# A change to a kernel

A Trainium2 kernel in Tile. Each change is traced through the code before it is run; then its result is given, and at the end why.

## The inputs

The reference program's inputs, by name, type and shape:

~~~text
x: float32 [16, 128, 32, 32]
L0_conv_w_qkv: float32 [1536, 128]
L0_conv_b_qkv: float32 [1536]
L0_conv_w_out: float32 [128, 512]
L0_conv_b_out: float32 [128]
L1_conv_w1: float32 [128, 128, 3, 3]
L1_conv_w2: float32 [128, 128, 3, 3]
L1_conv_gamma1: float32 [128]
L1_conv_beta1: float32 [128]
L1_conv_gamma2: float32 [128]
L1_conv_beta2: float32 [128]
~~~

## The kernel

This version passes the check below. Parts that the changes do not touch are left out, as marked.

~~~python
from contextlib import ExitStack, nullcontext
import concourse.bass as bass
import concourse.tile as tile
from concourse import bass_isa, mybir
from concourse.bass import ts
from concourse.masks import make_identity
from concourse._compat import with_exitstack
F32 = mybir.dt.float32
BF16 = mybir.dt.bfloat16
AF = mybir.ActivationFunctionType
ALU = mybir.AluOpType
AX = mybir.AxisListType
PSUM = bass.MemoryType.PSUM
NH = 4
A_LEVELS = 15.0
W_LEVELS = 7.0
BN_EPS = 1e-5
ALPHA_EPS = 1e-12
MAGIC = 12582912.0
FACTOR = 24.0
SUM_LIMIT = 1e20
SUM_RATIO = 8.0
def general_attention(nc, tc, xt, wqkv_sb, bqkv_sb, bv_bc, wo_sb, bo_sb, ident):
    P = 128
    B = len(xt)
    C, N = xt[0].shape
    HALF = 512
    NHF = N // HALF
    NCH = N // P
    IPH = HALF // P
    qscale = float(C) ** -0.5
    with ExitStack() as ph:
        pool = lambda name, bufs, **kw: ph.enter_context(tc.tile_pool(name=name, bufs=bufs, **kw))
# ... lines 34 to 39 left out
        ps_s = pool("ps_s", 2, space=PSUM)
        ps_t = pool("ps_t", 2, space=PSUM)
        ps_m = pool("ps_m", 2, space=PSUM)
        qk, vs, ots, pts = {}, {}, {}, {}
        def project_qk(b, h, part):
            which, hf = divmod(part, NHF)
            if part == 0:
                qk[b, h] = [
                    qkp.tile([P, N], F32, tag=f"qk{w}", name=f"qk{w}_{b}_{h}") for w in range(2)
                ]
            ps = ps_m.tile([P, HALF], F32, tag="mm", name=f"psqk_{b}_{h}_{part}")
# ... lines 51 to 59 left out
        def project_v(b, j):
            if j == 0:
                vs[b] = vp.tile([P, NCH, NH * P], F32, tag="v", name=f"v_{b}")
            ps = ps_m.tile([P, NH * P], F32, tag="mm", name=f"psv_{b}_{j}")
            nc.tensor.matmul(
                ps,
                lhsT=xt[b][:, ts(j, P)],
                rhs=wqkv_sb[:, 2].rearrange("p h o -> p (h o)"),
                start=True,
                stop=True,
            )
            nc.vector.tensor_tensor(vs[b][:, j, :], ps, bv_bc, ALU.add)
        def softmax(b, h, c):
            q, k = qk[b, h]
            ps = ps_s.tile([P, N], F32, tag="s", name=f"pss_{b}_{h}_{c}")
# ... lines 75 to 82 left out
            nmax = smp.tile([P, 1], F32, tag="nmax", name=f"nmax_{b}_{h}_{c}")
            nc.vector.tensor_reduce(nmax, ps, AX.X, ALU.max, negate=True)
            e = ep.tile([P, N], F32, tag="e", name=f"e_{b}_{h}_{c}")
            rsum = smp.tile([P, 1], F32, tag="rsum", name=f"rsum_{b}_{h}_{c}")
            nc.scalar.activation(e, ps, AF.Exp, bias=nmax, accum_out=rsum)
            rinv = smp.tile([P, 1], F32, tag="rinv", name=f"rinv_{b}_{h}_{c}")
# ... lines 89 to 91 left out
        def transpose(b, h, c, e):
            hf, i = divmod(c, IPH)
            if i == 0:
                pts[b, h, hf] = ptp.tile([P, NCH, HALF], F32, tag="pt", name=f"pt_{b}_{h}_{hf}")
            pt = pts[b, h, hf]
            for g in range(NCH // 4):
                ps = ps_t.tile([P, 4, P], F32, tag="t", name=f"pst_{b}_{h}_{c}_{g}")
# ... lines 99 to 105 left out
        def attend(b, h, hf):
            if (h, hf) == (0, 0):
                ots[b] = otp.tile([P, NH, N], F32, tag="ot", name=f"ot_{b}")
            pt = pts.pop((b, h, hf))
            ps = ps_m.tile([P, HALF], F32, tag="mm", name=f"psa_{b}_{h}_{hf}")
            for j in range(NCH):
# ... lines 112 to 117 left out
                )
            nc.scalar.copy(ots[b][:, h, ts(hf, HALF)], ps)
        def project_out(b, hf):
            ps = ps_m.tile([P, HALF], F32, tag="mm", name=f"pso_{b}_{hf}")
            for h in range(NH):
                nc.tensor.matmul(
                    ps,
                    lhsT=wo_sb[:, h, :],
                    rhs=ots[b][:, h, ts(hf, HALF)],
                    start=(h == 0),
                    stop=(h == NH - 1),
                )
            dst = xt[b][:, ts(hf, HALF)]
            nc.vector.scalar_tensor_tensor(dst, ps, bo_sb, dst, ALU.add, ALU.add)
        later = {}
        def at(step, fn, *args):
            later.setdefault(step, []).append((fn, args))
        for part in range(2 * NHF):
            project_qk(0, 0, part)
        for j in range(NCH):
            project_v(0, j)
        heads = [(b, h) for b in range(B) for h in range(NH)]
        n_steps = len(heads) * NCH
        step = 0
        while step < n_steps or later:
            if step < n_steps:
                hi, c = divmod(step, NCH)
                b, h = heads[hi]
                e = softmax(b, h, c)
                at(step + 2, transpose, b, h, c, e)
                if c % IPH == IPH - 1:
                    at(step + 3, attend, b, h, c // IPH)
                if (h, c) == (NH - 1, NCH - 1):
                    for hf in range(NHF):
                        at(step + 4 + hf, project_out, b, hf)
                if hi + 1 < len(heads) and c % 2 == 0:
                    project_qk(*heads[hi + 1], c // 2)
                if h == NH - 1 and b + 1 < B:
                    project_v(b + 1, c)
            for fn, args in later.pop(step, ()):
                fn(*args)
            step += 1
def fast_path(
    nc, tc, x, xturned, wqk, wvo, bo, bnp, x1d, y1d, out, bo_sb, bnp_sb, quad, wq, sc, flag, conv_weights,
    constants,
):
    P = 128
    B, C, N = x.shape
    HALF = 512
    NHF = N // HALF
    NCH = N // P
    Q = 32
    W = 32
    H = N // W
    NTAP = 9
    RPH = HALF // W
    NPAD = 3
    qscale = float(C) ** -0.5
    outer = ExitStack()
    keep = outer.enter_context(tc.tile_pool(name="keep", bufs=1))
    padp = outer.enter_context(tc.tile_pool(name="pad", bufs=1))
    qtp = outer.enter_context(tc.tile_pool(name="qt", bufs=2))
    sums = keep.tile([P, B * NH, N // Q], F32, name="sums")
    ones = sums[:, 0 : 2 * P // (N // Q), :].rearrange("p g k -> p (g k)")
    nc.gpsimd.memset(ones, 1.0)
    STATS = nc.vector.BN_STATS_DIM
    early = [keep.tile([P, (B - 1) * NHF, STATS], F32, name=f"early{n}") for n in range(2)]
    late = [
        keep.tile([P, 3 + 3 * STATS], F32, name=f"late{n}") for n in range(2)
# ... lines 187 to 189 left out
    AWAY = range(2, B - 1)
    ys = [None if b in AWAY else keep.tile([P, N], F32, name=f"y{b}") for b in range(B)]
    pads = []
    for i in range(NPAD):
        t = padp.tile([P, H + 2, W + 2], BF16, name=f"pad{i}")
        nc.gpsimd.memset(t, 0.0)
        pads.append(t)
    def quantize(b, src, scale, bias, r0=0, r1=H):
        cut = slice(r0 * W, r1 * W)
        t = qtp.tile([P, (r1 - r0) * W], F32, tag="qt", name="qt")
        if b == B - 1 and scale == A_LEVELS and r1 == H:
            nc.vector.tensor_scalar(t, src[:, cut], scale, 0.0, ALU.mult, ALU.max)
        else:
            nc.scalar.activation(t, src[:, cut], AF.Relu, bias=bias, scale=scale)
        nc.vector.tensor_scalar(t, t, A_LEVELS, MAGIC, ALU.min, ALU.add)
        into = pads[b % NPAD][:, r0 + 1 : r1 + 1, 1 : W + 1]
        t = t.rearrange("p (h w) -> p h w", w=W)
        if b == B - 1:
            return nc.vector.tensor_scalar(into, t, MAGIC, FACTOR, ALU.subtract, ALU.mult)
        return nc.vector.tensor_scalar(into, t, MAGIC, None, ALU.subtract)
    def place(n, b, i):
        if b < B - 1:
            return early[n][:, b * NHF + i, :]
        k = 3 + i * STATS
        return late[n][:, k : k + STATS]
    def gather(n):
        nc.vector.bn_aggr(late[n][:, 1:3], early[n].rearrange("p g s -> p (g s)"))
        nc.vector.tensor_scalar(
            late[n][:, 2:3], late[n][:, 2:3], float((B - 1) * N), None, ALU.mult
        )
    def conv(pool, tag, b, n, r, rows=RPH, group=None, after=None):
        ps = pool.tile([P, rows, W], F32, tag=tag, name=f"psc{n}_{b}_{r}")
        for tap in range(NTAP):
            dy, dx = divmod(tap, 3)
            last = nc.tensor.matmul(
                ps,
                lhsT=wq[n][:, tap, :],
# ... lines 227 to 230 left out
        ps = ps.rearrange("p h w -> p (h w)")
        if group is not None:
            with tc.issue_after(after) if after else nullcontext():
                nc.vector.bn_stats(place(n, b, group), ps)
        nc.scalar.copy(ys[b][:, r * W : (r + rows) * W], ps)
        return last
    def statistics(b, n):
        for hf in range(NHF):
            last = nc.vector.bn_stats(place(n, b, hf), ys[b][:, ts(hf, HALF)])
        return last
    gs = keep.tile([P, 2], F32, name="gs")
    be = keep.tile([P, 2], F32, name="be")
    eps = keep.tile([P, 1], F32, name="eps")
    STEP = 128.0
    cleared = nc.gpsimd.memset(eps, BN_EPS)
    down = keep.tile([P, 1], F32, name="down")
    nc.gpsimd.memset(down, -STEP)
    ss = keep.tile([P, 2], F32, name="ss")
    def bn_constants():
        for n, mult in enumerate((A_LEVELS, 1.0)):
            over = 1.0 / FACTOR if n == 0 else 1.0
            gamma, beta = bnp_sb[:, 2 * n : 2 * n + 1], bnp_sb[:, 2 * n + 1 : 2 * n + 2]
            nc.vector.tensor_scalar(gs[:, n : n + 1], gamma, sc[n], mult * over, ALU.mult, ALU.mult)
            shift = STEP if n == 0 else 0.0
            nc.vector.tensor_scalar(be[:, n : n + 1], beta, mult, shift, ALU.mult, ALU.add)
            nc.vector.tensor_scalar(ss[:, n : n + 1], sc[n], sc[n], over * over, ALU.mult, ALU.mult)
    def bn_params(n):
        new = lambda what: keep.tile([P, 1], F32, name=f"{what}{n}")
        mv = keep.tile([P, 2], F32, name=f"mv{n}")
# ... lines 260 to 276 left out
    ext = keep.tile([P, 2, B], F32, name="ext")
    def sums_range(b):
        flat = sums[:, b * NH : (b + 1) * NH, :].rearrange("p g k -> p (g k)")
        nc.vector.tensor_reduce(ext[:, 0, b : b + 1], flat, AX.X, ALU.min)
        nc.vector.tensor_reduce(ext[:, 1, b : b + 1], flat, AX.X, ALU.max)
    def check_sums():
        sums_range(B - 1)
        bad = keep.tile([P, 1], F32, name="bad")
        even = keep.tile([P, B], F32, name="even")
# ... lines 286 to 292 left out
        worst = keep.tile([P, 1], F32, name="worst")
        nc.gpsimd.partition_all_reduce(worst, bad, P, bass_isa.ReduceOp.max)
        return worst
    with ExitStack() as ph:
        pool = lambda name, bufs, **kw: ph.enter_context(tc.tile_pool(name=name, bufs=bufs, **kw))
        once = pool("once", 1)
        xp = pool("x", 2)
        up = pool("u", 2)
        xtp = pool("xt", 3)
        zp = pool("z", 1)
        pjp = pool("pj", 1)
        ep = pool("e", 3)
        esp = pool("es", 2)
# ... lines 306 to 309 left out
        accp = pool("acc", 2)
        stp = pool("stage", 1)
        ps_s = pool("ps_s", 3, space=PSUM)
        ps_a = pool("ps_a", 1, space=PSUM)
        ps_m = pool("ps_m", 1, space=PSUM)
        PH = P // 2
        TOP, BOTTOM = slice(0, PH), slice(PH, P)
        LANES = (TOP, BOTTOM)
        NK = NCH // 2
        xt, us, xts, es, sides, avs, psa, accs, evs = {}, {}, {}, {}, {}, {}, {}, {}, {}
        zs, pjs, vlast = {}, {}, []
        exps, sums_added, attended, quantized, pe = [], [], [], [], []
        stepped = []
        combined = {}
        heads = [(b, h) for b in range(B) for h in range(NH)]
        LAST = len(heads) - 1
        def product(out_, lhsT, rhs, start=True, stop=True):
            with tc.issue_after(pe[0]) if pe else nullcontext():
                done = nc.tensor.matmul(out_, lhsT=lhsT, rhs=rhs, start=start, stop=stop)
            pe[:] = [done.ins]
            return done
        lane = [0]
        def halves(out_, lhsT, rhs, start=True, stop=True):
            for t in (lane[0], 1 - lane[0]):
                done = product(out_[LANES[t]], lhsT(t), rhs, start, stop)
            return done
        def load(b, queue=nc.sync):
            xt[b] = xp.tile([P, N], F32, tag="x", name=f"x{b}")
            queue.dma_start(out=xt[b], in_=x[b])
        wqk_sb = once.tile([P, NH, 2 * P + 1], F32, tag="rows", name="wqk_sb")
        wvo_sb = once.tile([P, NH, 2 * P + 1], F32, tag="tiles", name="wvo_sb")
        xt[0] = xp.tile([P, N], F32, tag="x", name="x0")
        nc.sync.dma_start(out=wqk_sb[0 : P // 2, 0], in_=wqk[0 : P // 2, 0])
        nc.scalar.dma_start(out=wqk_sb[P // 2 :, 0], in_=wqk[P // 2 :, 0])
        for hf in range(NHF):
            for i, queue in enumerate((nc.sync, nc.scalar)):
                half = (ts(i, P // 2), ts(hf, HALF))
                queue.dma_start(out=xt[0][half], in_=x[0][half])
        def load_turned(b, j, queue=nc.sync):
            xts[b, j] = xtp.tile([P, 7, 2, PH], F32, tag="xt", name=f"xt_{b}_{j}")
            queue.dma_start(out=xts[b, j][:, 0:4], in_=xturned[b, j])
        def load_rest(behind):
            with tc.issue_after(behind):
                nc.scalar.dma_start(out=wqk_sb[:, 1:], in_=wqk[:, 1:])
                nc.scalar.dma_start(out=bo_sb, in_=bo)
                nc.scalar.dma_start(out=bnp_sb, in_=bnp)
                load_turned(0, 1)
                nc.sync.dma_start(out=wvo_sb, in_=wvo)
        def warm_up(n):
            for _ in range(n):
                product(unread, ones[:, 0:P], ones)
        at_sb = once.tile([P, NH, P], F32, name="at_sb")
        au_sb = once.tile([P, NH], F32, name="au_sb")
        bt_sb = once.tile([P, NH, P], F32, name="bt_sb")
        wb_sb = once.tile([P, 7, 2, PH], F32, name="wb_sb")
        bl_sb = once.tile([P, 2, P], F32, name="bl_sb")
        bo2_sb = once.tile([P, 1], F32, name="bo2_sb")
        def fold_a(h):
            wq_h, wk_h, bq_h = wqk_sb[:, h, 0:P], wqk_sb[:, h, P : 2 * P], wqk_sb[:, h, 2 * P :]
            if h == 0:
                ps = ps_m.tile([P, P], F32, tag="mm", name=f"ps_a_{h}")
                bias = ps_a.tile([P, 1], F32, tag="a1", name="ps_a_bias")
            else:
                ps = ps_s.tile([P, P + 1], F32, tag="s", name=f"ps_a_{h}")
                bias = ps[:, P:]
            product(ps[:, 0:P], wq_h, wk_h)
            product(bias, wk_h, bq_h)
            nc.vector.tensor_scalar(at_sb[:, h, :], ps[:, 0:P], qscale, None, ALU.mult)
            folded = nc.vector.tensor_scalar(au_sb[:, h : h + 1], bias, qscale, None, ALU.mult)
# ... lines 379 to 381 left out
        def differences(v):
            nc.vector.tensor_tensor(v[:, S2], v[:, S3], v[:, A22], ALU.subtract)
            nc.vector.tensor_tensor(
                v[:, S1 : S4 + 1],
                v[:, A11 : A12 + 1],
                v[:, S2 : S2 + 1].to_broadcast([P, 2, *v.shape[2:]]),
                ALU.add,
            )
        def turned_differences(b, j):
            v = xts[b, j]
            nc.vector.tensor_tensor(v[:, S3], v[:, S3], v[:, A11], ALU.subtract)
            differences(v)
        def fold_b():
            ps = ps_m.tile([P, NH, P], F32, tag="mm", name="ps_b")
            for h in range(NH):
                product(ps[:, h, :], wvo_sb[:, h, 0:P], wvo_sb[:, h, P : 2 * P])
            nc.scalar.copy(bt_sb, ps)
        def place_b():
            for a in range(2):
                nc.scalar.copy(
                    wb_sb[:, 2 * a : 2 * a + 2],
                    bt_sb[:, :, LANES[a]].rearrange("p (q c) o -> p c q o", c=2),
                )
            nc.vector.tensor_tensor(wb_sb[:, S3], wb_sb[:, S3], wb_sb[:, A11], ALU.subtract)
            differences(wb_sb)
            nc.scalar.copy(bl_sb, bt_sb[:, 2:4])
            nc.vector.tensor_tensor(
                bl_sb[:, 0, BOTTOM], bt_sb[:, 2, BOTTOM], bt_sb[:, 2, TOP], ALU.subtract
            )
        def fold_bo():
            ps = ps_s.tile([P, 1], F32, tag="s", name="ps_bo")
            for h in range(NH):
                product(
                    ps,
                    wvo_sb[:, h, P : 2 * P],
                    wvo_sb[:, h, 2 * P :],
                    start=(h == 0),
                    stop=(h == NH - 1),
                )
            nc.vector.tensor_tensor(bo2_sb, ps, bo_sb, ALU.add)
        def project_u(g, hf, ps=None):
            b, h = heads[g]
            if hf == 0:
                us[g] = up.tile([P, N], F32, tag="u", name=f"u_{g}")
            if ps is None:
                ps = ps_m.tile([P, HALF], F32, tag="mm", name=f"psu_{g}_{hf}")
# ... lines 428 to 435 left out
        A11, A12, S3, A22, S2, S1, S4 = range(7)
        B12, B11, B22, B21, T4, T3, T2 = range(7)
        T1 = B12
        def project_v(k, pool_, tag):
            b = B - 1
            ps = pool_.tile([P, 2, 2 * P], F32, tag=tag, name=f"psv_{k}")
# ... lines 442 to 444 left out
            if k == 0:
                vlast.append(zp.tile([P, NK, 7, 2, PH], F32, tag="z", name="vlast"))
# ... lines 447 to 452 left out
        def keys_of(b, h, k):
            if b == B - 1 and h >= 2:
                return vlast[0][:, k, :, h - 2]
            return xts[b, k // 2][:, :, k % 2]
        def score(ps, b, g, j, queries, cut=slice(0, HALF)):
            halves(ps[:, cut], lambda t: xt[b][:, ts(2 * j + t, PH)], us[g][:, queries])
        def mix(e):
            nc.vector.tensor_tensor(e[:, T3], e[:, B12], e[:, B22], ALU.add)
            nc.vector.tensor_tensor(
                e[:, T1 : T2 + 1 : T2 - T1], e[:, B12 : B11 + 1], e[:, B11 : T3 + 1 : T3 - B11], ALU.subtract
            )
            return nc.vector.tensor_tensor(e[:, T4], e[:, T2], e[:, B21], ALU.add)
        def scores(g, k):
            b, h = heads[g]
            e = es[g, k] = ep.tile([P, 7, HALF], F32, tag="e", name=f"e_{g}_{k}")
            tiles = ((0, 1), (1, 1), (0, 0), (1, 0))
            for i, (c, m) in enumerate(tiles[2:] + tiles[:2] if (g, k) == (0, 0) else tiles):
                ps = ps_s.tile([P, HALF], F32, tag="s", name=f"pss_{g}_{k}_{i}")
# ... lines 471 to 477 left out
            if k == 0:
                sides[g] = esp.tile([P, NHF, HALF], F32, tag="es", name=f"es_{g}")
# ... lines 480 to 482 left out
        def attend(g, k):
            b, h = heads[g]
            e, v = es.pop((g, k)), keys_of(b, h, k)
            if k == 0:
                psa[g] = [
                    ps_a.tile([P, HALF], F32, tag=f"a{i}", name=f"psa_{g}_{i}") for i in range(4)
# ... lines 489 to 504 left out
        def evacuate(g):
            evs[g] = [evp.tile([P, HALF], F32, tag=f"s{i}", name=f"ev_{g}_{i}") for i in range(4)]
            for to, ps in zip(evs[g], psa.pop(g)):
                nc.scalar.copy(to, ps)
        def combine(g, part):
            sa, sb, s3, sd = evs[g]
            if part == 0:
                y = avs[g, "y"] = evp.tile([P, HALF], F32, tag="y", name=f"y_{g}")
                nc.scalar.copy(y[TOP], s3[BOTTOM])
                nc.scalar.copy(y[BOTTOM], sd[TOP])
                nc.scalar.copy(sd[TOP], sd[BOTTOM])
                nc.vector.tensor_tensor(y, sa, y, ALU.add)
                return
            y = avs[g, "y"]
            if part == 1:
                nc.scalar.copy(s3[BOTTOM], y[TOP])
                nc.vector.tensor_tensor(y, y, s3, ALU.add)
            elif part == 2:
                nc.scalar.copy(sa[BOTTOM], y[BOTTOM])
                avs[g] = avp.tile([P, N], F32, tag="av", name=f"av_{g}")
                nc.vector.tensor_tensor(avs[g][:, HALF:], y, sd, ALU.add)
                nc.vector.tensor_tensor(avs[g][:, 0:HALF], sa, sb, ALU.add)
                evs.pop(g), avs.pop((g, "y"))
        def quadrant_sums(total):
            n = total.shape[1] // Q
            part = smp.tile([P, n], F32, tag=f"part{n}", name="part")
            nc.vector.tensor_reduce(
                part,
                total.rearrange("p (k c) -> p k c", c=Q),
                AX.X,
                ALU.add,
                apply_transpose=True,
            )
            return part
        def sum_up(g):
            with tc.issue_after(combined[g + 1, 0]) if g + 1 < LAST else nullcontext():
                sides[g] = quadrant_sums(sides[g].rearrange("p a n -> p (a n)"))
        def inverse_sums(g, part, cut):
            n = (cut.stop - cut.start) // Q
            rinv = sums[:, g, cut.start // Q : cut.stop // Q]
            if g == LAST:
                ps = ps_m.tile([P, n], F32, tag="mm", name=f"psr_{g}_{cut.start}")
                w = part.shape[1] // n
                for i in range(w):
                    product(ps, quad, part[:, ts(i, n)], start=(i == 0), stop=(i == w - 1))
                nc.vector.reciprocal(rinv, ps)
            else:
                side = smp.tile([Q, P // Q, n], F32, tag="side", name=f"side_{g}")
                for a in range(P // Q):
                    nc.vector.tensor_copy(side[:, a, :], part[ts(a, Q), :])
                total = smp.tile([Q, n], F32, tag="total", name=f"total_{g}")
                nc.vector.tensor_reduce(total, side.rearrange("p a k -> p k a"), AX.X, ALU.add)
                first, second = total[:, 0 : n // 2], total[:, n // 2 :]
                nc.vector.tensor_tensor(first, first, second, ALU.add)
                nc.vector.reciprocal(rinv[0:Q, :], total)
                for a in range(1, P // Q):
                    nc.vector.tensor_copy(rinv[ts(a, Q), :], rinv[0:Q, :])
            rb = rbp.tile([P, N], F32, tag="rb", name=f"rb_{g}")[:, cut]
            nc.vector.transpose(rb, rinv.unsqueeze(2).to_broadcast([P, n, Q]))
            return rb
        def normalise(g):
            b, h = heads[g]
            rb = inverse_sums(g, sides.pop(g), slice(0, N))
            av = avs.pop(g)
            if b == B - 1:
                nc.vector.tensor_tensor(av, av, rb, ALU.mult)
                if h < 2:
                    avs[g] = av
                    return
                nc.vector.tensor_tensor(accs[b], accs[b], av, ALU.add)
                nc.vector.scalar_tensor_tensor(accs[b], accs[b], bo2_sb, xt[b], ALU.add, ALU.add)
                return
            if h % 2 == 0:
                zs[b] = zp.tile([P, 7, HALF], F32, tag="z", name=f"z_{b}_{h}")
            z = zs[b]
# ... lines 580 to 585 left out
        def project_plain(g, m):
            b, h = heads[g]
            av = avs[g]
            ps = ps_m.tile([P, HALF], F32, tag="mm", name=f"pso_{g}_{m}")
            halves(ps, lambda t: bt_sb[:, h, LANES[t]], av[:, ts(m, HALF)])
            if h == 0:
                if m == 0:
                    accs[b] = accp.tile([P, N], F32, tag="acc", name=f"acc_{b}")
                nc.scalar.copy(accs[b][:, ts(m, HALF)], ps)
            else:
                half = accs[b][:, ts(m, HALF)]
                own = pjp.tile([P, HALF], F32, tag=("sa", "sb")[m], name=f"own_{m}")
                nc.scalar.copy(own, ps)
                nc.vector.tensor_tensor(half, half, own, ALU.add)
            if m:
                avs.pop(g)
        def project_out(b, pair, bank):
            z = zs[b]
            four = [
                [(0, A11, B11)],
                [(1, A22, T4), (0, A12, B21)],
                [(1, S2, T2), (0, S4, B22)],
                [(1, S1, T1)],
            ]
            four[3 * pair].append((1 - pair, S3, T3))
            ps = ps_m.tile([P, HALF], F32, tag="mm", name=f"pso_{b}_{pair}_{bank}")
            for t, weight, head in four[bank]:
                product(ps[LANES[t]], wb_sb[:, weight, pair], z[:, head])
            if (b, pair) not in pjs:
                names = ("sa", "sb", "s3", "sd", "y", "s2")
                pjs[b, pair] = [
                    pjp.tile([P, HALF], F32, tag=n, name=f"{n}_{b}_{pair}") for n in names
                ]
            sa, sb, s3, sd, y, s2 = pjs[b, pair]
            if bank == 0:
                if pair == 0:
                    nc.scalar.copy(sa, ps)
                    nc.scalar.copy(y[BOTTOM], ps[BOTTOM])
                else:
                    nc.scalar.copy(sa[TOP], ps[TOP])
            elif bank == 1:
                nc.scalar.copy(sb, ps)
            elif bank == 2:
                nc.scalar.copy(s3[TOP], ps[TOP])
                nc.scalar.copy(s2[TOP], ps[BOTTOM])
            else:
                nc.scalar.copy(sd[BOTTOM], ps[BOTTOM])
                nc.scalar.copy(sd[TOP], ps[BOTTOM])
                if pair == 1:
                    nc.scalar.copy(y[BOTTOM], ps[TOP])
        def gather_out(b, pair, part):
            sa, sb, s3, sd, y, s2 = pjs[b, pair]
            if part == 0:
                nc.vector.tensor_tensor(y[TOP], sa[TOP], s2[TOP], ALU.add)
            elif part == 1:
                with tc.issue_after(stepped[1]):
                    nc.scalar.copy(s3[BOTTOM], y[TOP])
                nc.vector.tensor_tensor(y, y, s3, ALU.add)
                with tc.issue_after(stepped[3]):
                    nc.scalar.copy(sa[BOTTOM], y[BOTTOM])
            else:
                pjs.pop((b, pair))
                for half, first, second in ((1, y, sd), (0, sa, sb)):
                    if pair == 0:
                        if half:
                            accs[b] = accp.tile([P, N], F32, tag="acc", name=f"acc_{b}")
                        to = accs[b][:, ts(half, HALF)]
                        nc.vector.tensor_tensor(to, first, second, ALU.add)
                    else:
                        to = accs[b][:, ts(half, HALF)]
                        nc.vector.tensor_tensor(first, first, second, ALU.add)
                        nc.vector.tensor_tensor(to, to, first, ALU.add)
                if pair:
                    nc.vector.scalar_tensor_tensor(accs[b], accs[b], bo2_sb, xt[b], ALU.add, ALU.add)
                    nc.sync.dma_start(out=x1d[b], in_=accs[b])
        GROUPS = [(0, HALF), (HALF, 3 * N // 4), (3 * N // 4, N)]
        FIRST_UNIT = [0, NCH, NCH + NCH // 2, 2 * NCH]
        units, totals = {}, {}
        def group_unit(u):
            i = max(k for k in range(len(GROUPS)) if FIRST_UNIT[k] <= u)
            wide = HALF // (GROUPS[i][1] - GROUPS[i][0])
            return i, [wide * (u - FIRST_UNIT[i]) + m for m in range(wide)]
        def score_unit(u):
            b, h = heads[LAST]
            if u % 4 == 0:
                units[u // 4] = ep.tile([P, 7, HALF], F32, tag="e", name=f"e_{LAST}_{u}")
            e = units[u // 4][:, u % 4]
            i, keys = group_unit(u)
            ps = ps_s.tile([P, HALF], F32, tag="s", name=f"pss_{LAST}_{u}")
            n = HALF // len(keys)
            for m, key in enumerate(keys):
                score(ps, b, LAST, key, slice(*GROUPS[i]), slice(m * n, (m + 1) * n))
            exps[:] = [nc.scalar.activation(e, ps, AF.Exp).ins]
        def attend_unit(u):
# ... lines 680 to 685 left out
            if u == FIRST_UNIT[i]:
                psa[LAST, i] = ps_a.tile([P, HALF], F32, tag=f"a{i}", name=f"psa_{LAST}_{i}")[:, 0:n]
            elif u == FIRST_UNIT[i] + 1:
                if i == 0:
                    sides[LAST] = esp.tile([P, NHF, HALF], F32, tag="es", name=f"es_{LAST}")
                elif i == 2:
                    avs[LAST] = avp.tile([P, N], F32, tag="av", name=f"av_{LAST}")
                totals[i] = sides[LAST][:, i] if i < 2 else avs[LAST][:, 0:HALF]
                nc.vector.tensor_tensor(totals[i], units[(u - 1) // 4][:, (u - 1) % 4], e, ALU.add)
            else:
                nc.vector.tensor_tensor(total, total, e, ALU.add)
            for m, key in enumerate(keys):
                c, k = divmod(key, NK)
                v = keys_of(b, h, k)
                attended[:] = [
                    halves(
                        psa[LAST, i],
                        lambda t: v[:, (A11, S3)[t] + c],
                        e[:, ts(m, n)],
                        start=(key == 0),
# ... lines 706 to 708 left out
            if final:
                avs[LAST, i] = psa[LAST, i]
                sides[LAST, i] = quadrant_sums(total)
            elif u + 1 == FIRST_UNIT[i + 1]:
                if i == 0:
                    avs["last"] = stp.tile([P, N], F32, tag="y", name=f"y_{LAST}")
                avs[LAST, i] = avs["last"][:, slice(*GROUPS[i])]
                nc.scalar.copy(avs[LAST, i], psa[LAST, i])
                sides[LAST, i] = quadrant_sums(total)
        def normalise_group(i):
            b, h = heads[LAST]
            x1 = accs[b]
            cut = slice(*GROUPS[i])
            rb = inverse_sums(LAST, sides.pop((LAST, i)), cut)
            nc.vector.tensor_tensor(rb, avs.pop((LAST, i)), rb, ALU.mult)
            nc.vector.tensor_tensor(x1[:, cut], x1[:, cut], rb, ALU.add)
            done = quantize(b, x1, A_LEVELS, 0.0, cut.start // W, cut.stop // W)
            quantized[:] = [done.ins]
            if i == len(GROUPS) - 1:
                nc.sync.dma_start(out=x1d[b], in_=x1)
        filters = once.tile([P, 6, 3, P], BF16, name="filters")
        taps1 = wq[0].rearrange("p (y x) o -> p y x o", x=3)
        D = H // 4
        PAIRS = ((1, 2), (3, 4), (0, 5))
# ... lines 733 to 749 left out
        def transform_rows(b):
            pad = pads[b % NPAD]
            works[b] = once.tile([P, 6, D, W + 2], BF16, tag="rows", name=f"rows_{b}")
# ... lines 753 to 756 left out
            t = once.tile([P, H + H // 2, row], BF16, tag="tiles", name=f"parts_{b}")
# ... lines 758 to 774 left out
        def rows_of(b, k):
            if k in (0, 5):
                ends = works[b][:, 0:2].rearrange("p k i w -> p (k i w)")
                return ends.rearrange("p (i r w) -> p i r w", r=2, w=W + 2)[:, :, k // 5]
            return works[b][:, k + 1]
        def rows_product(b, pair):
            ps = ps_m.tile([P, 2, D, W], F32, tag="mm", name=f"psw_{b}_{pair}")
# ... lines 782 to 790 left out
            if pair != 1:
                ms[b, pair] = qtp.tile([P, 2, 2, D * W], F32, tag="qt", name=f"m_{b}_{pair}")
# ... lines 793 to 795 left out
        def rows_output(b):
            inner, outer_ = ms.pop((b, 0)), ms.pop((b, 2))[:, 0]
            if b in AWAY:
                ys[b] = stp.tile([P, N], F32, tag="y", name=f"y_{b}")
            both = once.tile([P, 2, 2, D * W], F32, tag="tiles", name=f"both_{b}")
# ... lines 801 to 821 left out
        def first_statistics(b):
            statistics(b, 0)
            if b in AWAY:
                nc.sync.dma_start(out=y1d[b - AWAY.start], in_=ys[b])
        def first_conv(r, rows, group):
            with tc.issue_after(attended[0]):
                attended[:] = [conv(ps_s, "s", B - 1, 0, r, rows, group, quantized[0]).ins]
        def keep_clock():
            ps = ps_a.tile([P, HALF], F32, tag="a1", name="unread")
            flat = wq[0].rearrange("p t o -> p (t o)")
            with tc.issue_after(attended[0]):
                for _ in range(16):
                    nc.tensor.matmul(
                        ps, lhsT=wq[1][:, 0, :], rhs=flat[:, 0:HALF], start=True, stop=True
                    )
        def preload(table):
            last = units[2 * NCH // 4 - 1]
            nc.scalar.activation(keep.tile([P, 1], F32, name="unused"), last[:, 3, HALF - 1 :], table)
        def load_second():
            with tc.issue_after(exps[0]):
                load(1, nc.scalar)
        def late_bn_constants():
            with tc.issue_after(sums_added[0]):
                bn_constants()
        later = {}
        def at(step, half, fn, *args):
            later.setdefault(2 * step + half, []).append((fn, args))
        def run(step, half):
            for fn, args in later.pop(2 * step + half, ()):
                fn(*args)
        unread = ps_a.tile([P, 2 * P], F32, tag="a0", name="unread")
        warm_up(3)
        fold_a(0)
        for hf in range(NHF):
            warm_up(1)
            ps = ps_a.tile([P, HALF], F32, tag=f"a{2 + hf}", name=f"psu_0_{hf}")
# ... lines 858 to 872 left out
        for g in range(LAST):
            b, h = heads[g]
            end = (g + 1) * NK
            at(end + 1, 0, sum_up, g)
            at(end, 1, evacuate, g)
            at(end + 1, 0, combine, g, 0)
            at(end + 1, 1, combine, g, 1)
            at(end + 2, 0, combine, g, 2)
            if b < B - 1:
                at(end + (3 if h % 2 else 5), 0, normalise, g)
            elif g < LAST - 1:
                at(end + 3, 0, normalise, g)
            else:
                at(end + 2, 1, normalise, g)
            at(max(g * NK + 1, 2), 0, project_u, g + 1, 0)
            at(max(g * NK + 2, 3), 0, project_u, g + 1, 1)
            if b < B - 1 and h % 2:
                pair = h // 2
                when = ((5, 1), (6, 1), (7, 0), (7, 1))
                for (step, half), bank in zip(when, ((0, 2, 3, 1), (2, 0, 3, 1))[pair]):
                    at(end + step, half, project_out, b, pair, bank)
                at(end + 8, 0, gather_out, b, pair, 0)
                at(end + 8, 0, gather_out, b, pair, 1)
                at(end + 9, 0, gather_out, b, pair, 2)
            elif b == B - 1 and h < 2:
                for m, (step, half) in enumerate((((4, 1), (5, 1)), ((5, 0), (5, 1)))[h]):
                    at(end + step, half, project_plain, g, m)
            if h == NH - 1:
                at(end + 9, 1, lambda b: quantize(b, accs[b], A_LEVELS, 0.0), b)
                at(end + 10, 0, transform_rows, b)
                at(end + 10, 1, sums_range, b)
                for i in range(len(PAIRS)):
                    at(end + 11 + (i + 1) // 2, (i + 1) % 2, rows_product, b, i)
                at(end + 13, 1, rows_output, b)
                at(end + 14, 0, first_statistics, b)
                if b + 2 < B:
                    at(end + 9, 1, load, b + 2, nc.scalar)
            if h == 2 and b + 1 < B:
                at(end - 2, 0, load_turned, b + 1, 0)
                at(end + 2, 1, turned_differences, b + 1, 0)
                at(end + 3, 0, load_turned, b + 1, 1)
                at(end + 6, 1, turned_differences, b + 1, 1)
        for k, (step, half) in enumerate(((8, 0), (8, 1), (9, 1), (10, 1))):
            at(n_steps - 12 + step, half, project_v, k, *((ps_m, "mm") if k in (0, 3) else (ps_s, "s")))
        at(n_steps + 2, 1, gather, 0)
        for step in range(n_steps):
            g, k = divmod(step, NK)
            scores(g, k)
            run(step, 0)
            if step > 0:
                attend(*divmod(step - 1, NK))
            run(step, 1)
        n_units, lag, next_ = 2 * NCH, 4, 0
        for u in range(n_units):
# ... lines 927 to 954 left out
    with ExitStack() as ph:
        pool = lambda name, bufs, **kw: ph.enter_context(tc.tile_pool(name=name, bufs=bufs, **kw))
# ... lines 957 to 962 left out
        FILTERED = (3, 5, 7, 9, 11, 13)
        D = H // 2
        middle = padf.tile([P, 2, 3, P], BF16, name="middle")
        taps = wq[1].rearrange("p (y x) o -> p y x o", x=3)
        weights = (taps[:, 0], middle[:, 0], middle[:, 1], taps[:, 2])
        filtered_pads = [
            padf.tile([P, H + 2, W + 2], BF16, name=f"padf{i}") for i in range(2)
        ]
        def prepare(behind):
            with tc.issue_after(behind):
                for t in filtered_pads:
                    for edge in (
                        (slice(None), slice(0, H + 2, H + 1), slice(None)),
                        (slice(None), slice(1, H + 1), slice(0, W + 2, W + 1)),
                    ):
                        nc.vector.tensor_copy(t[edge], pads[1][edge])
                nc.vector.tensor_tensor(middle[:, 1], taps[:, 0], taps[:, 2], ALU.add)
                nc.vector.tensor_tensor(middle[:, 0], middle[:, 1], taps[:, 1], ALU.add)
                nc.vector.tensor_tensor(middle[:, 1], middle[:, 1], taps[:, 1], ALU.subtract)
        scale1, bias1 = bn_params(0)
        for lo, hi in ((0, 2), (2, 5), (5, len(AWAY))):
            back = resp.tile([P, hi - lo, N], F32, name=f"back{lo}")
# ... lines 985 to 987 left out
        x1 = resp.tile([P, B, N], F32, name="res")
        for some in (slice(0, B - 1), slice(B - 1, B)):
            nc.sync.dma_start(out=x1[:, some], in_=x1d[some].rearrange("b c n -> c b n"))
        def quantize2(b, r0=0, r1=H):
            pad = filtered_pads[FILTERED.index(b) % 2] if b in FILTERED else pads[b % NPAD]
            t = steps.tile([P, (r1 - r0) * W], BF16, tag="steps", name="steps")
# ... lines 994 to 1007 left out
            rows[b] = rowp.tile([P, 4, D, W + 2], BF16, tag="rows", name=f"rows2_{b}")
# ... lines 1009 to 1015 left out
        def filtered_conv(b):
            m = [None] * 4
            for k in (1, 2, 0, 3):
                m[k] = ps_c.tile([P, D, W], F32, tag="c", name=f"psf_{b}_{k}")
# ... lines 1020 to 1028 left out
            new = lambda what: sump.tile([P, D, W], F32, tag=what, name=f"{what}_{b}")
# ... lines 1030 to 1075 left out
def quantized_convs(nc, tc, xt, wq, sc, bnp_sb, out):
    P = 128
    B = len(xt)
    C, N = xt[0].shape
    HALF = 512
    NHF = N // HALF
    W = 32
    H = N // W
    NTAP = 9
    RPH = HALF // W
    with ExitStack() as ctx:
        const = ctx.enter_context(tc.tile_pool(name="bn", bufs=1))
        padp = ctx.enter_context(tc.tile_pool(name="pad", bufs=1))
        yp = ctx.enter_context(tc.tile_pool(name="y", bufs=1))
        tp = ctx.enter_context(tc.tile_pool(name="tmp", bufs=3))
        ps_c = ctx.enter_context(tc.tile_pool(name="ps_c", bufs=6, space=PSUM))
        pads = []
        for b in range(B):
            t = padp.tile([P, H + 2, W + 2], BF16, tag=f"pad{b}", name=f"pad{b}")
            nc.gpsimd.memset(t, 0.0)
            pads.append(t)
        def quantize(b, src, scale, bias):
            t = tp.tile([P, N], F32, tag="qt", name="qt")
            nc.scalar.activation(t, src, AF.Relu, bias=bias, scale=scale)
            nc.vector.tensor_scalar(t, t, A_LEVELS, MAGIC, ALU.min, ALU.add)
            nc.gpsimd.tensor_scalar(
                pads[b][:, 1 : H + 1, 1 : W + 1],
                t.rearrange("p (h w) -> p h w", w=W),
                MAGIC,
                1.0,
                ALU.subtract,
                ALU.mult,
            )
        def conv(b, n, stats):
            y = yp.tile([P, N], F32, tag=f"y{b}", name=f"y{n}_{b}")
            for hf in range(NHF):
                ps = ps_c.tile([P, RPH, W], F32, tag="c", name=f"psc{n}_{b}_{hf}")
# ... lines 1113 to 1126 left out
        def bn_params(n, stats, mult):
            new = lambda what: const.tile([P, 1], F32, name=f"{what}{n}")
            mv = const.tile([P, 2], F32, name=f"mv{n}")
# ... lines 1130 to 1150 left out
        stats = [
            const.tile([P, B * NHF, nc.vector.BN_STATS_DIM], F32, name=f"stats{n}") for n in range(2)
# ... lines 1153 to 1163 left out
        for b in range(B):
            t = tp.tile([P, N], F32, tag="ot", name="ot")
# ... lines 1166 to 1186 left out
):
    nc = tc.nc
    B, C, N = x.shape
    P = 128
    assert C == P
    NTAP = 9
    Q = 32
    NCH = N // P
    const = ctx.enter_context(tc.tile_pool(name="const", bufs=1))
    bo_sb = const.tile([P, 1], F32, name="bo_sb")
    bnp_sb = const.tile([P, 4], F32, name="bnp_sb")
    ident = const.tile([P, P], F32, name="ident")
    quad = const.tile([P, P], F32, name="quad")
    qrow = const.tile([P, Q], F32, name="qrow")
    def constants(after_pool, after_vector):
        with tc.issue_after(after_pool):
            make_identity(nc, ident)
        with tc.issue_after(after_vector):
            nc.vector.tensor_tensor(qrow, ident[:, 0:Q], ident[:, Q : 2 * Q], ALU.add)
            nc.vector.tensor_tensor(qrow, qrow, ident[:, 2 * Q : 3 * Q], ALU.add)
            nc.vector.tensor_tensor(qrow, qrow, ident[:, 3 * Q : 4 * Q], ALU.add)
            for a in range(P // Q):
                nc.vector.tensor_copy(quad[:, ts(a, Q)], qrow)
    wq, sc = [], []
    for n in range(2):
        wq.append(const.tile([P, NTAP, P], BF16, name=f"wq{n}"))
        sc.append(const.tile([P, 1], F32, name=f"s{n}"))
    def conv_weights(n, wp, behind):
        cw = (cw1, cw2)[n]
        raw = wp.tile([P, NTAP * P], F32, tag="raw", name=f"raw{n}")
        with tc.issue_after(behind):
            nc.scalar.dma_start(out=raw, in_=cw.rearrange("i t o -> i (t o)"))
        pmax = wp.tile([P, 1], F32, name=f"pmax{n}")
        nc.vector.tensor_reduce(pmax, raw, AX.X, ALU.max, apply_absolute_value=True)
        alpha = wp.tile([P, 1], F32, name=f"alpha{n}")
        nc.gpsimd.partition_all_reduce(alpha, pmax, P, bass_isa.ReduceOp.max)
        nc.vector.tensor_scalar(alpha, alpha, ALPHA_EPS, None, ALU.add)
        ralpha = wp.tile([P, 1], F32, name=f"ralpha{n}")
# ... lines 1225 to 1232 left out
    flag = const.tile([1, 1], mybir.dt.int32, name="flag")
# ... lines 1234 to 1238 left out
    with tc.If(rerun > 0):
        with tc.tile_pool(name="xres", bufs=1) as xres:
            xt = []
            for b in range(B):
                t = xres.tile([P, N], F32, tag=f"x{b}", name=f"xg{b}")
                nc.scalar.dma_start(out=t, in_=x[b])
                xt.append(t)
            with tc.tile_pool(name="gen", bufs=1) as gen:
                wqkv_sb = gen.tile([P, 3, NH, P], F32, name="wqkv_sb")
                nc.scalar.dma_start(out=wqkv_sb, in_=wqkvT)
                wo_sb = gen.tile([P, NH, P], F32, name="wo_sb")
                nc.scalar.dma_start(out=wo_sb, in_=wvo[:, :, P : 2 * P])
                bqkv_sb = gen.tile([P, 3, NH], F32, name="bqkv_sb")
                nc.scalar.dma_start(out=bqkv_sb, in_=bqkv)
                bv_bc = gen.tile([P, NH * P], F32, name="bv_bc")
                nc.scalar.dma_start(out=bv_bc, in_=bv.broadcast_to([P, NH * P]))
                general_attention(nc, tc, xt, wqkv_sb, bqkv_sb, bv_bc, wo_sb, bo_sb, ident)
            quantized_convs(nc, tc, xt, wq, sc, bnp_sb, out)
def kernel(
    x,
# ... lines 1259 to 1268 left out
):
# ... lines 1270 to 1299 left out
    nc = bacc.Bacc("TRN2", target_bir_lowering=False, num_devices=1)
    arrays, args = {}, []
    for name, a in laid.items():
        a = np.ascontiguousarray(a)
        arrays[f"in_{name}_dram"] = a
        args.append(
            nc.dram_tensor(
                f"in_{name}_dram", a.shape, mybir.dt.from_np(a.dtype), kind="ExternalInput"
            ).ap()
        )
    args.append(nc.dram_tensor("x1_dram", (b, c, h * w), F32, kind="Internal").ap())
    args.append(nc.dram_tensor("y1_dram", (13, c, h * w), F32, kind="Internal").ap())
    args.append(nc.dram_tensor("out_0_dram", (b, c, h * w), F32, kind="ExternalOutput").ap())
    with tile.TileContext(nc) as tc:
        attention_then_quantized_convs(tc, *args)
    r = run_bass_kernel_spmd(nc, [arrays], core_ids=[0])
    return r.results[0]["out_0_dram"].reshape(b, c, h, w)
~~~

## The check

Each version is built for the chip and then run in the instruction-level simulator with its race detector on. The run must end, and the outputs must be finite and agree with the reference within bounds. A version can fail by a data race, a semaphore race, a deadlock, NaN or inf, wrong values, a read of memory that it has not written, or a refusal by the build. The simulator fills memory that was never written with NaN and refuses most reads of bytes that still belong to an earlier tile. Tile gives a tile its slot at its first write; tiles of one tag take their slots in the order in which the code first writes them, while other ready work may be reordered; a deadlock over slots is found when the kernel is built.

## Change 1, to the kernel above

~~~diff
--- before.py
+++ after.py
@@ -187,7 +187,7 @@
     ]
     for n in range(2):
         nc.gpsimd.memset(late[n][:, 0:1], float((B - 1) * N))
-    AWAY = range(2, B - 1)
+    AWAY = range(0, B - 1)
     ys = [None if b in AWAY else keep.tile([P, N], F32, name=f"y{b}") for b in range(B)]
     pads = []
     for i in range(NPAD):
@@ -299,7 +299,7 @@
         xp = pool("x", 2)
         up = pool("u", 2)
         xtp = pool("xt", 3)
-        zp = pool("z", 1)
+        zp = pool("z", 2)
         pjp = pool("pj", 1)
         ep = pool("e", 3)
         esp = pool("es", 2)
@@ -307,7 +307,7 @@
         evp = pool("ev", 1)
         smp = pool("small", 4)
         rbp = pool("rb", 1)
-        accp = pool("acc", 2)
+        accp = pool("acc", 1)
         stp = pool("stage", 1)
         ps_s = pool("ps_s", 3, space=PSUM)
         ps_a = pool("ps_a", 1, space=PSUM)
@@ -575,54 +575,57 @@
                 nc.vector.scalar_tensor_tensor(accs[b], accs[b], bo2_sb, xt[b], ALU.add, ALU.add)
                 return
             if h % 2 == 0:
-                zs[b] = zp.tile([P, 7, HALF], F32, tag="z", name=f"z_{b}_{h}")
-            z = zs[b]
+                zs[b, h // 2] = zp.tile([P, 7, HALF], F32, tag="z", name=f"z_{b}_{h}")
+            z = zs[b, h // 2]
             for m in range(NHF):
                 nc.vector.tensor_tensor(
                     z[:, 2 * (h % 2) + 1 - m], av[:, ts(m, HALF)], rb[:, ts(m, HALF)], ALU.mult
                 )
             if h % 2:
                 mix(z)
+        W0, W1, W2 = slice(0, HALF), slice(0, HALF // 2), slice(HALF // 2, HALF)
         def project_plain(g, m):
             b, h = heads[g]
             av = avs[g]
-            ps = ps_m.tile([P, HALF], F32, tag="mm", name=f"pso_{g}_{m}")
+            pool_, tag = (ps_s, "s") if (h, m) == (1, 0) else (ps_m, "mm")
+            ps = pool_.tile([P, HALF], F32, tag=tag, name=f"pso_{g}_{m}")
             halves(ps, lambda t: bt_sb[:, h, LANES[t]], av[:, ts(m, HALF)])
             if h == 0:
                 if m == 0:
+                    avs["first"] = stp.tile([P, N], F32, tag="y", name=f"first_{b}")
+                nc.scalar.copy(avs["first"][:, ts(m, HALF)], ps)
+            else:
+                if m == 0:
                     accs[b] = accp.tile([P, N], F32, tag="acc", name=f"acc_{b}")
-                nc.scalar.copy(accs[b][:, ts(m, HALF)], ps)
-            else:
-                half = accs[b][:, ts(m, HALF)]
                 own = pjp.tile([P, HALF], F32, tag=("sa", "sb")[m], name=f"own_{m}")
                 nc.scalar.copy(own, ps)
-                nc.vector.tensor_tensor(half, half, own, ALU.add)
+                nc.vector.tensor_tensor(accs[b][:, ts(m, HALF)], avs["first"][:, ts(m, HALF)], own, ALU.add)
             if m:
                 avs.pop(g)
-        def project_out(b, pair, bank):
-            z = zs[b]
+        def project_out(b, bank):
             four = [
-                [(0, A11, B11)],
-                [(1, A22, T4), (0, A12, B21)],
-                [(1, S2, T2), (0, S4, B22)],
-                [(1, S1, T1)],
+                [(0, A11, B11, W0), (1, S3, T3, W1)],
+                [(1, A22, T4, W0), (0, A12, B21, W0)],
+                [(1, S2, T2, W0), (0, S4, B22, W0)],
+                [(1, S1, T1, W0), (0, S3, T3, W2)],
             ]
-            four[3 * pair].append((1 - pair, S3, T3))
-            ps = ps_m.tile([P, HALF], F32, tag="mm", name=f"pso_{b}_{pair}_{bank}")
-            for t, weight, head in four[bank]:
-                product(ps[LANES[t]], wb_sb[:, weight, pair], z[:, head])
-            if (b, pair) not in pjs:
+            ps = ps_m.tile([P, HALF], F32, tag="mm", name=f"pso_{b}_{bank}")
+            for pair in range(2):
+                for t, weight, head, cut in four[bank]:
+                    nc.tensor.matmul(
+                        ps[LANES[t], cut],
+                        wb_sb[:, weight, pair],
+                        zs[b, pair][:, head, cut],
+                        start=(pair == 0),
+                        stop=(pair == 1),
+                    )
+            if b not in pjs:
                 names = ("sa", "sb", "s3", "sd", "y", "s2")
-                pjs[b, pair] = [
-                    pjp.tile([P, HALF], F32, tag=n, name=f"{n}_{b}_{pair}") for n in names
-                ]
-            sa, sb, s3, sd, y, s2 = pjs[b, pair]
+                pjs[b] = [pjp.tile([P, HALF], F32, tag=n, name=f"{n}_{b}") for n in names]
+            sa, sb, s3, sd, y, s2 = pjs[b]
             if bank == 0:
-                if pair == 0:
-                    nc.scalar.copy(sa, ps)
-                    nc.scalar.copy(y[BOTTOM], ps[BOTTOM])
-                else:
-                    nc.scalar.copy(sa[TOP], ps[TOP])
+                nc.scalar.copy(sa[TOP], ps[TOP])
+                nc.scalar.copy(y[BOTTOM, W1], ps[BOTTOM, W1])
             elif bank == 1:
                 nc.scalar.copy(sb, ps)
             elif bank == 2:
@@ -631,10 +634,9 @@
             else:
                 nc.scalar.copy(sd[BOTTOM], ps[BOTTOM])
                 nc.scalar.copy(sd[TOP], ps[BOTTOM])
-                if pair == 1:
-                    nc.scalar.copy(y[BOTTOM], ps[TOP])
-        def gather_out(b, pair, part):
-            sa, sb, s3, sd, y, s2 = pjs[b, pair]
+                nc.scalar.copy(y[BOTTOM, W2], ps[TOP, W2])
+        def gather_out(b, part):
+            sa, sb, s3, sd, y, s2 = pjs[b]
             if part == 0:
                 nc.vector.tensor_tensor(y[TOP], sa[TOP], s2[TOP], ALU.add)
             elif part == 1:
@@ -644,20 +646,12 @@
                 with tc.issue_after(stepped[3]):
                     nc.scalar.copy(sa[BOTTOM], y[BOTTOM])
             else:
-                pjs.pop((b, pair))
-                for half, first, second in ((1, y, sd), (0, sa, sb)):
-                    if pair == 0:
-                        if half:
-                            accs[b] = accp.tile([P, N], F32, tag="acc", name=f"acc_{b}")
-                        to = accs[b][:, ts(half, HALF)]
-                        nc.vector.tensor_tensor(to, first, second, ALU.add)
-                    else:
-                        to = accs[b][:, ts(half, HALF)]
-                        nc.vector.tensor_tensor(first, first, second, ALU.add)
-                        nc.vector.tensor_tensor(to, to, first, ALU.add)
-                if pair:
-                    nc.vector.scalar_tensor_tensor(accs[b], accs[b], bo2_sb, xt[b], ALU.add, ALU.add)
-                    nc.sync.dma_start(out=x1d[b], in_=accs[b])
+                pjs.pop(b)
+                acc = accs[b] = accp.tile([P, N], F32, tag="acc", name=f"acc_{b}")
+                nc.vector.tensor_tensor(acc[:, HALF:], y, sd, ALU.add)
+                nc.vector.tensor_tensor(acc[:, 0:HALF], sa, sb, ALU.add)
+                nc.vector.scalar_tensor_tensor(acc, acc, bo2_sb, xt[b], ALU.add, ALU.add)
+                nc.sync.dma_start(out=x1d[b], in_=acc)
         GROUPS = [(0, HALF), (HALF, 3 * N // 4), (3 * N // 4, N)]
         FIRST_UNIT = [0, NCH, NCH + NCH // 2, 2 * NCH]
         units, totals = {}, {}
@@ -886,16 +880,14 @@
                 at(end + 2, 1, normalise, g)
             at(max(g * NK + 1, 2), 0, project_u, g + 1, 0)
             at(max(g * NK + 2, 3), 0, project_u, g + 1, 1)
-            if b < B - 1 and h % 2:
-                pair = h // 2
-                when = ((5, 1), (6, 1), (7, 0), (7, 1))
-                for (step, half), bank in zip(when, ((0, 2, 3, 1), (2, 0, 3, 1))[pair]):
-                    at(end + step, half, project_out, b, pair, bank)
-                at(end + 8, 0, gather_out, b, pair, 0)
-                at(end + 8, 0, gather_out, b, pair, 1)
-                at(end + 9, 0, gather_out, b, pair, 2)
+            if b < B - 1 and h == NH - 1:
+                for bank, (step, half) in ((2, (5, 1)), (1, (6, 1)), (3, (7, 0)), (0, (7, 1))):
+                    at(end + step, half, project_out, b, bank)
+                at(end + 8, 0, gather_out, b, 0)
+                at(end + 8, 0, gather_out, b, 1)
+                at(end + 9, 0, gather_out, b, 2)
             elif b == B - 1 and h < 2:
-                for m, (step, half) in enumerate((((4, 1), (5, 1)), ((5, 0), (5, 1)))[h]):
+                for m, (step, half) in enumerate((((4, 1), (5, 1)), ((4, 1), (5, 0)))[h]):
                     at(end + step, half, project_plain, g, m)
             if h == NH - 1:
                 at(end + 9, 1, lambda b: quantize(b, accs[b], A_LEVELS, 0.0), b)
@@ -1308,7 +1300,7 @@
             ).ap()
         )
     args.append(nc.dram_tensor("x1_dram", (b, c, h * w), F32, kind="Internal").ap())
-    args.append(nc.dram_tensor("y1_dram", (13, c, h * w), F32, kind="Internal").ap())
+    args.append(nc.dram_tensor("y1_dram", (15, c, h * w), F32, kind="Internal").ap())
     args.append(nc.dram_tensor("out_0_dram", (b, c, h * w), F32, kind="ExternalOutput").ap())
     with tile.TileContext(nc) as tc:
         attention_then_quantized_convs(tc, *args)
~~~

### Trace

1. Hunks in order.
 - `AWAY` grows from images 2..14 to 0..14, so `keep` loses `y0` and `y1`, and the `stage` tag "y" gains two users.
 - `zp` goes from 1 to 2 buffers of 7*512*4 = 14336 B; `accp` goes from 2 to 1 of 4096 B.
 - `normalise` keys `zs` by (b, h // 2).
 - `project_plain` stages head 0 in `stp` tag "y", allocates `acc` at head 1, and takes one bank from `ps_s`.
 - `project_out` accumulates both pairs in PSUM with plain `nc.tensor.matmul`, and the S3*T3 product is split by columns W1/W2.
 - `gather_out` runs once per image.
 - The schedule has one `project_out` series per image, and `project_plain` of head 1 is earlier.
 - `y1_dram` goes from 13 to 15 rows.

2. Constants. The passing `AWAY` has B - 3 = 13 rows, so B = 16 and LAST = 63. The layout gives N = 1024, NCH = 8, NK = 4. `n_steps` is set in an unprinted line; `at(n_steps - 12 + step, ...)` for `project_v`, with `vlast` needed by head 62, agrees with 252. DRAM row `b - AWAY.start` runs 0..14 in 15 rows. Phase two reads `(5, len(AWAY))`, now 5..15, which is in bounds; the load lines themselves are left out.

3. Space. Phase one changes by +14336 - 8192 - 4096 = +2048 B. In phase two `keep` gives back 8192 B and the `back` tiles take two more images, 8192 B, for a net of zero. Several pools and tiles are in left-out lines, so no total can be formed. The growth is small.

4. Do two z slots suffice? For image b, `zs[b, 0]` is first written at step 16b+9 and head 1 fills it at 16b+11. `zs[b, 1]` starts at 16b+17 and is mixed at 16b+19. `project_out` reads both from (16b+21, 1) to (16b+23, 1). The next `zs[b+1, 0]` is at 16b+25. Image 0 gives 9, 17, 21..23, and then 25; image 14 gives 233, 241, 245..247. `vlast`, also 14336 B under tag "z", comes at (248, 0), after `zs[14, 0]`'s last reader at (247, 1). Image 15 makes no z. There is no slot cycle.

5. PSUM accumulation in `project_out`. Could a second start clear another group's bits? In bank 0, pair 0 issues `(0, A11, B11, W0)` on partitions 0..63 and `(1, S3, T3, W1)` on 64..127, both with start. Pair 1 then adds to the same regions. The PSUM page of the Trainium skill makes the cleared region the bank times the quadrants written, so TOP clears quadrants 0 and 1, BOTTOM 2 and 3. Every half of every bank holds exactly one group; bank 3 puts S1*T1 in BOTTOM and S3*T3 columns 256..511 in TOP. The groups are independent. The weight `wb_sb[:, weight, pair]` is [128, 64], its moving operand is 512 or 256 columns, and the output starts at 0 or 64: legal column tiles using the same full row tile.

6. The new matmuls leave the `pe` chain. Can pair 1 pass pair 0? They write the same bytes of one tile, so Tile's write dependency keeps that order, and the PSUM page says that matmuls complete in program order. A later "mm" user waits for this tile's release, and that release hangs only on z, which is already written, and on the scalar copies. No instruction earlier in the chain waits for a later mm tile.

7. Is any unwritten PSUM or SBUF byte read? Bank 0 BOTTOM holds columns 0..255 only, and the copy is `y[BOTTOM, W1]` from `ps[BOTTOM, W1]`. Bank 3 TOP holds W2 only, and the copy is `y[BOTTOM, W2]` from `ps[TOP, W2]`. So y BOTTOM is complete after banks 3 (7,0) and 0 (7,1). `sa[TOP]` comes from bank 0; `sa[BOTTOM]` from part 1, before part 2 reads `sa`. `s3[TOP]` and `s2[TOP]` come from bank 2, and `s3[BOTTOM]` from part 1. `sb` and `sd` are full. Gather starts at (8, 0), after all four banks. Every byte read has a writer.

8. Values. Before, each pair went through the same linear combination and the two were added. Now the product sums over both pairs are formed first, and the combination applied once. S3*T3 in W1 goes through bank 0 and W2 through bank 3, each with both pairs, and lands in y BOTTOM at its own columns. The result equals the old sum up to rounding.

9. `acc` with one buffer. `acc_b` is written at (16b+25, 0), read by its DMA and by `quantize` at (16b+25, 1); the next comes 16 steps later. At the end, `acc_14` is at (249, 0). With head 0 writing `acc_15` at 248, one slot would be claimed out of turn; the new code puts that head into `avs["first"]` instead. `acc_15` is first written by `project_plain(61, 0)` at (252, 1), after `acc_14`'s readers in code order. `normalise(62)` reads both halves at (254, 1), after (253, 0). The order holds.

10. The `stage` slot. Its users in order are `y_13` (237, 1; statistics and DMA at 238), `first_15` (248, 1 and 249, 1), and `y_14` (253, 1). The last reads of `first_15` are the adds at (252, 1) and (253, 0), ahead of `y_14`. They need `av` of head 61, normalised at (251, 0), and `own` in "sa"/"sb", whose image-14 users finish at (249, 0). `avs["last"]` comes from `attend_unit`; its place against `y_14` is in left-out lines, but neither of these calls is moved. The key "first" collides with no integer head key.

11. Is the key (252, 1) ever run? It falls in the left-out unit loop, yet `evacuate(62)` already uses `at(end, 1)` with end = 252, the same key. The bank from `ps_s` is released by the scalar copy into `own`, whose slot is free, and the matmul is in the chain in trace order. Score units queue behind it without a cycle.

12. Images 0 and 1 now stage. `rows_output(0)` writes the slot at (29, 1) and `first_statistics` reads and stores it at (30, 0); `y_1` follows at (45, 1). Phase two must rebind `ys[0]` and `ys[1]` from `back`; the loop covers indices 0..14, with its body left out.

13. Weighing. No printed line shows a fault. The riskiest access is the W1/W2 split read of partly written banks, closed by `nc.scalar.copy(y[BOTTOM, W2], ps[TOP, W2])` and its W1 twin. What stays open is 2048 B of growth and unseen lines around `back` and the unit loop. The forecast is a pass.

Verdict before the run: it passes the check (chance of passing: 82 in 100).

### Result

The version passed the check.

## Why change 1 passed

A near version deadlocked:

~~~text
DeadlockException: Deadlock detected!
Tile acc_14_12367 (needed by I-12368, InstTensorTensor from kernel.py::650) is waiting for a slot of tag 'acc' of pool 'acc' (bufs=1); all of that tag's slots are held by acc_15_12327.
If the tiles on a line above must be live at the same time, raise bufs= for their tag or give some of them another tag.
  line 1304, in kernel: with tile.TileContext(nc) as tc:
~~~

From that version to this one:

~~~diff
--- before.py
+++ after.py
@@ -593,11 +593,12 @@
             if h == 0:
                 if m == 0:
+                    avs["first"] = stp.tile([P, N], F32, tag="y", name=f"first_{b}")
+                nc.scalar.copy(avs["first"][:, ts(m, HALF)], ps)
+            else:
+                if m == 0:
                     accs[b] = accp.tile([P, N], F32, tag="acc", name=f"acc_{b}")
-                nc.scalar.copy(accs[b][:, ts(m, HALF)], ps)
-            else:
-                half = accs[b][:, ts(m, HALF)]
                 own = pjp.tile([P, HALF], F32, tag=("sa", "sb")[m], name=f"own_{m}")
                 nc.scalar.copy(own, ps)
-                nc.vector.tensor_tensor(half, half, own, ALU.add)
+                nc.vector.tensor_tensor(accs[b][:, ts(m, HALF)], avs["first"][:, ts(m, HALF)], own, ALU.add)
             if m:
                 avs.pop(g)
~~~

The place most likely to break was `accp = pool("acc", 1)`. Tile gives a slot at first write, and tiles of one tag claim slots in code order; the rule comes from the check's description, and the message shows it.

In the near version head 0 of image 15 did the first write of `acc_15`: `project_plain(60, 0)` is queued at 244 + 4 = (248, 1). `acc_14` is first written in `gather_out(14, 2)` at 240 + 9 = (249, 0). The message matches: `acc_14_12367`, needed by I-12368, an `InstTensorTensor`, waits while `acc_15_12327` holds the only slot. `acc_15` is still needed by later work, the add in `project_plain(61, m)` among it. That add reads `own` in tag "sa" or "sb", and image 14's `sa` and `sb` are last read by the `gather_out(14, 2)` that waits for the `acc` slot, so the slot could not come free. The kernel before the change had two buffers in `accp`, and it also first wrote `acc_14` earlier, in the gather of pair 0 at 232 + 9 = (241, 0), ahead of `acc_15` at (248, 1); the change removed both.

Here head 0 goes to `avs["first"]`, in `stp` tag "y". `acc_15` is first written by the `tensor_tensor` at head 1, at 248 + 4 = (252, 1). That is after `acc_14`'s add, its DMA and the `quantize` at (249, 1). The borrowed stage slot is free then: `y_13` is last used at (238, 0), and `y_14` is written at (253, 1), after the last read of `first_15` at (253, 0).

On a chip. No chip run of this version is shown, and a pass in the simulator leaves that open.

The trace in hindsight. The forecast was right, and step 9 decided it: it names head 0 at 248 as the write that would claim the slot out of turn, which is the near version's deadlock. Step 10 closes the other half, the stage slot. The recount agrees: acc at 249 and 252, z at 233, 241 and 245..247, `vlast` at 248, `y_14` at 253. Step 13 ranks the W1/W2 banks above the `acc` order, though the near run broke on the latter. The pass settles the open doubts on space (step 3), the unit loop and `avs["last"]` (steps 10 and 11) and the `back` loads (step 12), all of which rested on left-out lines. Step 2 inferred `n_steps` = 252, also unprinted.

To carry over. When a change cuts a Tile tag to one buffer, list the first write of each tile in code order, with its queued step, and check that the previous tile's first write comes before it and that the previous tile's last reader does not wait for the new tile or for work behind it; do the same for any tag that takes over the moved data.
